# Transformer layer: causal attention with relative bias, block-quantised gated feed-forward

A Trainium2 kernel in raw Bass, and a series of changes to it. Each change is traced through the code, then its result is given.

The kernel runs sixteen attention heads in two-head passes; each head is cut into twenty key-by-query groups, and `steps` unrolls them into slots that PE, ACT, DVE and Pool each walk in their own program order. PE fills `st`, `mx`, `misc` and `ov` in PSUM; ACT takes exponentials and evacuates, DVE forms low parts, row maxima and normalised outputs, Pool applies the band factors and some low parts, and SP moves the query and key weights, the shuffled query and key parts and the values. The single bank `misc` is shared by projections, spread maxima and output transposes, and `misc_free` makes PE wait for the last reader of the preceding event. A tail loop of four passes then does the output projection, two layer norms, the block quantisation and the gated feed-forward, storing each result from `res`. Order between engines is kept by counting semaphores, and most thresholds in the passes and the tail come from `at` or from the loop index.

## The inputs

The reference program's inputs, by name, type and shape:

~~~text
L0_attn_x: float32 [1, 2048, 128]
L0_attn_Wq: float32 [16, 128, 64]
L0_attn_Wk: float32 [16, 128, 64]
L0_attn_Wv: float32 [16, 128, 64]
L0_attn_Wp: float32 [1024, 128]
L0_attn_bp: float32 [128]
L0_attn_rel_table: float32 [33, 16]
L0_ffn_w_gate: float32 [352, 128]
L0_ffn_w_up: float32 [352, 128]
L0_ffn_w_down: float32 [128, 352]
~~~

## The kernel

This version passes the check below. Parts that the changes do not touch are left out, as marked.

~~~python
from contextlib import ExitStack
import concourse.bass as bass
from concourse import mybir
F32 = mybir.dt.float32
F16 = mybir.dt.float16
BF16 = mybir.dt.bfloat16
I32 = mybir.dt.int32
ALU = mybir.AluOpType
ACT = mybir.ActivationFunctionType
AX = mybir.AxisListType
RMAX = bass.bass_isa.ReduceOp.max
P = 128
T = 2048
C = 128
H = 16
D = 64
I = 352
BLOCK = 16
MAX_REL = 16
NT = T // P
NC4 = T // 512
NCH = T // 256
BAND = P + MAX_REL
VW = 2 * D + 2
BIG = 2.0 ** 100
EPS = 1e-5
GROUPS = []
for _c in range(NCH):
    _tiles = [(j, 256) for j in range(2 * _c + 1)] + [(2 * _c + 1, 128)]
    for _a in range(0, len(_tiles), 4):
        GROUPS.append((_c, [(j, 256 * n, w) for n, (j, w) in enumerate(_tiles[_a:_a + 4])]))
NG = len(GROUPS)
LAST_GROUP = [max(g for g in range(NG) if GROUPS[g][0] == c) for c in range(NCH)]
def group_columns(g):
    _, tiles = GROUPS[g]
    return tiles[-1][1] + tiles[-1][2]
def band_regions(g):
    c, tiles = GROUPS[g]
    out = []
    for j, col, _ in tiles:
        if j == 2 * c:
            out.append((col, BAND, 0))
        if j == 2 * c + 1:
            out.append((col, P, 0))
        if j == 2 * c - 1:
            out.append((col, MAX_REL, P))
    return out
BANDED = [g for g in range(NG) if band_regions(g)]
N_BAND = sum(len(band_regions(g)) for g in range(NG))
def bands_through(g):
    return sum(len(band_regions(x)) for x in range(g + 1))
def max_items():
    pieces = [(i, n) for i in range(NT) for n in range((i + 1) // 4)]
    items = []
    for a, b in zip(pieces[::2], pieces[1::2]):
        items.append(([(a[0], 512 * a[1], 512, 0), (b[0], 512 * b[1], 512, 512)], [4 * a[0] + a[1], 4 * b[0] + b[1]]))
    for tiles, keys, pitch in (((2, 6), 384, 512), ((10, 14), 384, 512), ((1, 5, 9, 13), 256, 256), ((0, 4, 8, 12), 128, 128)):
        items.append(([(i, 512 * ((i + 1) // 4), keys, pitch * n) for n, i in enumerate(tiles)],
                      [4 * i + (i + 1) // 4 for i in tiles]))
    return items
MAX_ITEMS = max_items()
NM = len(MAX_ITEMS)
MAX_SLOT = {}
_n = 0
for _s in range(3, 17):
    for _k in range(2 if _s >= 13 else 1):
        MAX_SLOT.setdefault(_s, []).append(_n)
        _n += 1
assert _n == NM
PROJ_SLOT = {0: [0], 1: [1], 2: [2], 3: [3]}
MB_SLOT = {17: [0], 18: [1], 19: [2, 3]}
M16_SLOT = 16
LAG = 3
POOL_LO = {g for g in range(NG) if g in (2, 4, 6, 9, 12, 14, 17)}
def lows_through(g, pool):
    return sum(1 for x in range(g + 1) if (x in POOL_LO) == pool)
def misc_events(u, heads=10 ** 9):
    h, s = divmod(u, NG)
    prep = h + 1 < heads
    out = [("proj", h + 1, c) for c in PROJ_SLOT.get(s, []) if prep]
    mbs = [("mb", h + 1, c) for c in MB_SLOT.get(s, []) if prep]
    out += mbs[:1]
    hh, g = divmod(u - LAG - 1, NG)
    if g in LAST_GROUP and hh % 2 == 1:
        out.append(("tr", hh, LAST_GROUP.index(g)))
    return out + mbs[1:]
def event_before(u, n, heads):
    if n:
        return misc_events(u, heads)[n - 1]
    u -= 1
    while not misc_events(u, heads):
        u -= 1
    return misc_events(u, heads)[-1]
def layer_kernel(nc, x, wq, wk, wv, wp, bp, rel_table, w_gate, w_up, w_down, out):
    band_dram = nc.dram_tensor("band_scratch", (2, H, P * (BAND + 1)), F32, kind="Internal").ap()
    with ExitStack() as ctx:
        def sb(name, shape, dt=F32):
            return ctx.enter_context(nc.sbuf_tensor(name, shape, dt))
        def pb(name, cols):
            return ctx.enter_context(nc.psum_tensor(name, [P, cols], F32))
        def sem(name):
            return ctx.enter_context(nc.semaphore(name))
        st = [pb("scoresT0", 1024), pb("scoresT1", 1024)]
        mx = pb("max_scores", 1024)
        ov = pb("out_acc", 512)
        misc = pb("misc", 512)
# ... lines 107 to 165 left out
        def ot(pair):
            v = vo[:].rearrange("p (q two) n -> p q (two n)", two=2)
            return v[:, bass.ds(pair, 1), 0:T].rearrange("p q n -> p (q n)")
        x_in, w_in, wv_in, t_in, small_in = sem("x_in"), sem("w_in"), sem("wv_in"), sem("t_in"), sem("small_in")
        consts = sem("consts")
# ... lines 171 to 174 left out
        v_ready, v_hi, v_lo = sem("v_ready"), sem("v_hi"), sem("v_lo")
        wquant, wt_ready, wt_done = sem("wquant"), sem("wt_ready"), sem("wt_done")
        dve = sem("dve_chain")
        w_loaded = [sem("w_loaded0"), sem("w_loaded1")]
        v_loaded = [sem("v_loaded0"), sem("v_loaded1")]
        proj_ready, qk_hi, qk_lo = sem("proj_ready"), sem("qk_hi_done"), sem("qk_lo_done")
        shuf = [sem(f"shuffled{c}") for c in range(NC4)]
        mx_filled, mx_reduced, m16_ready = sem("mx_filled"), sem("mx_reduced"), sem("m16_ready")
        mxt_ready = sem("mxt_ready")
        mb_ready, mb_done = sem("mb_ready"), sem("mb_done")
        st_ready, exp_done, hi_done = sem("st_ready"), sem("exp_done"), sem("hi_done")
        band_done, lo_dve, lo_pool = sem("band_done"), sem("lo_dve"), sem("lo_pool")
        pv_done, rden_ready, norm_done = sem("pv_done"), sem("rden_ready"), sem("norm_done")
        tr_ready, tr_done = sem("tr_ready"), sem("tr_done")
        out_sem = sem("out_sem")
        mv_rd = sem("mv_rd")
        rstd_free = sem("rstd_free")
        y_ps, y_sb, yt_ps, x1_rd, var_rd, std_rd = (sem(n) for n in ("y_ps", "y_sb", "yt_ps", "x1_rd", "var_rd", "std_rd"))
        xq_rd, xqt_ps, xqt_rd, gu_ps, silu_rd, hid_rd, hq_rd, hqt_ps, hqt_rd, z_ps, fin_rd = (
            sem(n) for n in ("xq_rd", "xqt_ps", "xqt_rd", "gu_ps", "silu_rd", "hid_rd", "hq_rd", "hqt_ps", "hqt_rd",
                             "z_ps", "fin_rd"))
        def at(i, h, per, k):
            return i * (2 * per) + (h * per + k)
        def held(eng, value):
            if not isinstance(value, int):
                eng.compute_val(value)
            return value
        def load_w(sp, i, h):
            p = h % 2
            for n, w in enumerate((wq, wk)):
                src = w[bass.ds(i * 2 + h, 1), :, :].rearrange("o c d -> (o c) d")
                sp.dma_start(wqk[p][:, D * n:D * n + D], src).then_inc(w_loaded[p], 16)
        def shuffle(sp, i, h):
            p = h % 2
            parts = [held(sp, at(i, h, NC4, c + 1)) for c in range(NC4)]
            free = held(sp, at(i, h - 1, NG, 0)) if h else 0
            for c in range(NC4):
                cols = slice(512 * c, 512 * c + 512)
                sp.wait_ge(qk_lo, parts[c])
                if h:
                    sp.wait_ge(st_ready, free)
                for dst, src in ((ma[p][0:D], t_hi[0:D]), (ma[p][D:P], t_hi[0:D]), (sa[p][0:D], t_hi[D:P]),
                                 (sa[p][D:P], t_lo[D:P]), (mb[p][0:D], t_lo[0:D]), (sc[p][0:D], t_hi[D:P])):
                    sp.dma_start(dst[:, cols], src[:, cols]).then_inc(shuf[c], 16)
        def load_v(sp, i, h):
            p = h % 2
            if h >= 1:
                sp.wait_ge(pv_done, at(i, h - 1, NG, 0))
            src = v16[:, bass.ds(i * 2 + h, 1), :, :].rearrange("p o t w -> p (o t w)")
            sp.dma_start(vs[p][:, :], src).then_inc(v_loaded[p], 16)
        def misc_free(pe, i, event):
            kind, h, c = event
            if kind == "proj":
                pe.wait_ge(qk_lo, at(i, h, NC4, c + 1))
            elif kind == "mb":
                pe.wait_ge(mb_done, at(i, h, NC4, c + 1))
            else:
                pe.wait_ge(tr_done, i * NCH + ((h - 1) // 2 * NCH + c + 1))
        def project(pe, i, h, c):
            p = h % 2
            pe.wait_ge(w_loaded[p], i * 32 + (h // 2 + 1) * 32)
            pe.matmul(misc[:, 0:512], wqk[p][:], xt[:, 512 * c:512 * c + 512], start=True, stop=True).then_inc(proj_ready, 1)
        def max_fill(pe, i, h, n):
            p = h % 2
            segs, _ = MAX_ITEMS[n]
            for c in range(max(t for t, _, _, _ in segs) // 4 + 1):
                pe.wait_ge(shuf[c], i * 192 + 96 * (h + 1))
            if h or n:
                pe.wait_ge(mx_reduced, at(i, h, NM, n))
            for t, key, keys, col in segs:
                end = (t + 1) * P
                own = key <= t * P < key + keys
                beside = not own and key <= t * P - MAX_REL < key + keys
                last = pe.matmul(mx[:, col:col + keys], ma[p][:, t * P:t * P + P], sa[p][:, key:key + keys],
                                 start=True, stop=not (own or beside))
                if own:
                    a = max(key, t * P - MAX_REL) if t else 0
                    b0 = a - (t * P - MAX_REL)
                    last = pe.matmul(mx[:, col + a - key:col + end - key], idb[:],
# ... lines 254 to 261 left out
        def spread_max(pe, i, h, c):
            pe.wait_ge(m16_ready, at(i, h, 1, 1))
            for n in range(4):
                t = 4 * c + n
                last = pe.matmul(misc[:, P * n:P * n + P], m16[:, t:t + 1].to_broadcast([P, P]), id16[:],
                                 start=True, stop=True)
            last.then_inc(mb_ready, 1)
        def scores(pe, i, h, g):
            p, b = h % 2, g % 2
            c, tiles = GROUPS[g]
            if h or g >= 2:
                pe.wait_ge(exp_done, at(i, h, NG, g - 1))
            for n in range(c // 2 + 1):
                pe.wait_ge(shuf[n], i * 192 + 96 * (h + 1))
            pe.wait_ge(mb_done, at(i, h, NC4, c // 2 + 1))
            for j, col, w in tiles:
                q0 = 256 * c + 256 - w
# ... lines 279 to 281 left out
                pe.matmul(o, sa[p][:, keys], ma[p][:, q0:q0 + w], start=True, stop=False)
                last = pe.matmul(o, sc[p][:, keys], mb[p][:, q0:q0 + w], start=False, stop=not diagonal)
                if diagonal:
                    last = pe.matmul(st[b][:, col:col + P], idb[:], mask_t[:], start=False, stop=True)
            last.then_inc(st_ready, 1)
        def weigh(pe, i, h, g):
            p, b = h % 2, g % 4
            c, tiles = GROUPS[g]
            first = g == 0 or GROUPS[g - 1][0] != c
            if first:
                pe.wait_ge(v_loaded[p], i * 16 + (h // 2 + 1) * 16)
                if h or c:
                    pe.wait_ge(norm_done, at(i, h, NCH, c))
            pe.wait_ge(hi_done, at(i, h, NG, g + 1))
            if g in POOL_LO:
                pe.wait_ge(lo_pool, at(i, h, lows_through(NG - 1, True), lows_through(g, True)))
            else:
                pe.wait_ge(lo_dve, at(i, h, lows_through(NG - 1, False), lows_through(g, False)))
            start = first
            for j, col, w in tiles:
                v_hi1 = vs[p][:, j * VW:j * VW + D + 1]
                v_low = vs[p][:, j * VW + D + 1:j * VW + 2 * D + 1]
                for n in range(w // P):
# ... lines 305 to 308 left out
                              skip_group_check=True)
                    start = False
                    pe.matmul(o, pl[b][:, col + P * n:col + P * n + P], v_hi1, start=False, stop=end,
                              skip_group_check=True)
                    last = pe.matmul(o[:, 0:D], ph[b][:, col + P * n:col + P * n + P], v_low, start=False, stop=end,
                                     skip_group_check=True)
            last.then_inc(pv_done, 1)
        def turn_out(pe, i, h, c):
            pe.wait_ge(norm_done, at(i, h, NCH, c + 1))
            for n in range(2):
                last = pe.transpose(misc[:, P * n:P * n + P], on[:, 2 * c + n, :], id32[:])
            last.then_inc(tr_ready, 1)
        def qk_high(act, i, h, c):
            act.wait_ge(proj_ready, at(i, h, NC4, c + 1))
            if h:
                act.wait_ge(shuf[c], i * 192 + 96 * h)
            act.activation(t_hi[:, 512 * c:512 * c + 512], misc[:, 0:512], ACT.Copy, scale=s_q).then_inc(qk_hi, 1)
        def keep_max(act, i, h, c):
            act.wait_ge(mb_ready, at(i, h, NC4, c + 1))
            if h:
                act.wait_ge(st_ready, at(i, h - 1, NG, 0))
            act.activation(mb[h % 2][D:P, 512 * c:512 * c + 512], misc[D:P, 0:512], ACT.Copy).then_inc(mb_done, 1)
        def keep_out(act, i, h, c):
            act.wait_ge(tr_ready, i * NCH + ((h - 1) // 2 * NCH + c + 1))
            act.activation(ot(i + (h - 1) // 2)[:, 256 * c:256 * c + 256], misc[:, 0:256], ACT.Copy).then_inc(tr_done, 1)
        def exps(act, i, h, g):
            act.wait_ge(st_ready, at(i, h, NG, g + 1))
            if h or g >= 4:
                act.wait_ge(pv_done, at(i, h, NG, g - 3))
            n = group_columns(g)
            act.activation(pr[:, g % 4, 0:n], st[g % 2][:, 0:n], ACT.Exp, scale=e_scale).then_inc(exp_done, 1)
        def prob_high(act, i, h, g):
            act.wait_ge(exp_done, at(i, h, NG, g + 1))
            if g in BANDED:
                act.wait_ge(band_done, at(i, h, N_BAND, bands_through(g)))
            n = group_columns(g)
            act.activation(ph[g % 4][:, 0:n], pr[:, g % 4, 0:n], ACT.Copy).then_inc(hi_done, 1)
        def band(pool, i, h, g):
            if g not in BANDED:
                return
            probs = held(pool, at(i, h, NG, g + 1))
            for col, w, b0 in band_regions(g):
                o = pr[:, g % 4, col:col + w]
                f = bias_factor[:, bass.ds(i * 2 + h, 1), b0:b0 + w].rearrange("p o n -> p (o n)")
                pool.wait_ge(bfac_ready, 1)
                pool.wait_ge(exp_done, probs)
                pool.tensor_tensor(o, o, f, ALU.mult).then_inc(band_done, 1)
        def prob_low(eng, i, h, g, done):
            eng.wait_ge(hi_done, at(i, h, NG, g + 1))
            n = group_columns(g)
            eng.tensor_tensor(pl[g % 4][:, 0:n], pr[:, g % 4, 0:n], ph[g % 4][:, 0:n], ALU.subtract).then_inc(done, 1)
        def qk_low(v, i, h, c):
            v.wait_ge(qk_hi, at(i, h, NC4, c + 1))
            cols = slice(512 * c, 512 * c + 512)
            v.scalar_tensor_tensor(t_lo[:, cols], misc[:, 0:512], s_q, t_hi[:, cols], ALU.mult, ALU.subtract)\
                .then_inc(qk_lo, 1)
        def max_reduce(v, i, h, n):
            segs, outs = MAX_ITEMS[n]
            v.wait_ge(mx_filled, at(i, h, NM, n + 1))
            keys, pitch = segs[0][2], segs[1][3]
            src = mx[:, 0:pitch * len(segs)].rearrange("p (s k) -> p s k", k=pitch)[:, :, 0:keys]
            flat = mxp[:].rearrange("p t n -> p (t n)")
            v.tensor_reduce(flat[:, outs[0]:outs[-1] + 1:outs[1] - outs[0]], src, AX.X, ALU.max).then_inc(mx_reduced, 1)
        def max_combine(v, i, h):
            v.wait_ge(mx_reduced, at(i, h, NM, NM))
            v.tensor_reduce(mxt[:], mxp[:], AX.X, ALU.max).then_inc(mxt_ready, 1)
            v.wait_ge(mxt_ready, at(i, h, 1, 1))
            if h:
                v.wait_ge(mb_ready, at(i, h, NC4, 0))
            v.tensor_scalar(m16[:], mxt[:], 2.0 ** -21, None, ALU.mult).then_inc(m16_ready, 1)
        def normalise(v, i, h, c):
            v.wait_ge(pv_done, at(i, h, NG, LAST_GROUP[c] + 1))
            o = ov[:, 0:2 * (D + 1)].rearrange("p (a d) -> p a d", a=2)
            if h or c:
                v.wait_ge(norm_done, at(i, h, NCH, c))
            v.reciprocal(rden[:].rearrange("p (a o) -> p a o", o=1), o[:, :, D:D + 1]).then_inc(rden_ready, 1)
            v.wait_ge(rden_ready, at(i, h, NCH, c + 1))
            if h >= 2:
                v.wait_ge(tr_ready, i * NCH + ((h - 2) // 2 * NCH + c + 1))
            v.scalar_tensor_tensor(on[:, 2 * c:2 * c + 2, D * (h % 2):D * (h % 2) + D], o[:, :, 0:D], un_v,
                                   rden[:].rearrange("p (a o) -> p a o", o=1).to_broadcast([P, 2, D]),
                                   ALU.mult, ALU.mult).then_inc(norm_done, 1)
        def lagged(u, lag):
            return divmod(u - lag, NG)
        def slot(engine, eng, i, u, begin=0, end=10 ** 9):
            h, s = divmod(u, NG)
            heads = -(-end // NG)
            here = u < end
            prep = here and h + 1 < heads
            old = lambda lag: begin <= u - lag < end
            events = [(n, e) for n, e in enumerate(misc_events(u, heads)) if e[0] != "tr" or old(LAG + 1)]
            items = MAX_SLOT.get(s, []) if prep else []
            if engine == "pe":
                def use_misc(n, e):
                    misc_free(eng, i, event_before(u, n, heads))
                    {"proj": project, "mb": spread_max, "tr": turn_out}[e[0]](eng, i, e[1], e[2])
                if here:
                    scores(eng, i, h, s)
                early = [(n, e) for n, e in events if (e[0], e[2]) != ("mb", 3)]
                for n, e in early:
                    use_misc(n, e)
                for n in items[:1]:
                    max_fill(eng, i, h + 1, n)
                if old(LAG):
                    weigh(eng, i, *lagged(u, LAG))
                for n in items[1:]:
                    max_fill(eng, i, h + 1, n)
                for n, e in events[len(early):]:
                    use_misc(n, e)
            elif engine == "act":
                if here:
                    exps(eng, i, h, s)
                if prep:
                    for c in PROJ_SLOT.get(s, []):
                        qk_high(eng, i, h + 1, c)
                if old(1):
                    prob_high(eng, i, *lagged(u, 1))
                for _, e in events:
                    if e[0] == "mb":
                        keep_max(eng, i, e[1], e[2])
                    if e[0] == "tr":
                        keep_out(eng, i, e[1], e[2])
            elif engine == "pool":
                if here:
                    band(eng, i, h, s)
                if old(1) and (u - 1) % NG in POOL_LO:
                    prob_low(eng, i, *lagged(u, 1), lo_pool)
            elif engine == "dve":
                if prep:
                    for c in PROJ_SLOT.get(s, []):
                        qk_low(eng, i, h + 1, c)
                for n in items[:1]:
                    max_reduce(eng, i, h + 1, n)
                if old(2) and (u - 2) % NG not in POOL_LO:
                    prob_low(eng, i, *lagged(u, 2), lo_dve)
                if old(LAG):
                    hh, g = lagged(u, LAG)
                    if g in LAST_GROUP:
                        normalise(eng, i, hh, LAST_GROUP.index(g))
                for n in items[1:]:
                    max_reduce(eng, i, h + 1, n)
                if prep and s == M16_SLOT:
                    max_combine(eng, i, h + 1)
        def steps(engine, eng):
            for u in range(LAG + 1):
                slot(engine, eng, 0, u)
            with eng.Fori(0, H // 2 - 1) as i:
                for u in range(LAG + 1, LAG + 1 + 2 * NG):
                    slot(engine, eng, i, u)
            for u in range(LAG + 1, 2 * NG + LAG + 1):
                slot(engine, eng, H // 2 - 1, u, begin=0, end=2 * NG)
        def fp4(v, src, dst, a, b, n, link):
            nb = n // BLOCK
            blocks = lambda t: t[:, 0:n].rearrange("p (b e) -> p b e", e=BLOCK)
            wide = lambda t: t[:, 0:nb].rearrange("p (b o) -> p b o", o=1).to_broadcast([P, nb, BLOCK])
            link(v.tensor_reduce(amax[:, 0:nb], blocks(src), AX.X, ALU.max, apply_absolute_value=True))
            link(v.tensor_scalar(qscale[:, 0:nb], amax[:, 0:nb], 1.0 / 6.0, 1e-12, ALU.mult, ALU.max))
            link(v.reciprocal(amax[:, 0:nb], qscale[:, 0:nb]))
            link(v.tensor_scalar(qinv[:, 0:nb], amax[:, 0:nb], 1.0 - 2.0 ** -22, None, ALU.mult))
            link(v.tensor_tensor(blocks(a), blocks(src), wide(qinv), ALU.mult))
            link(v.tensor_scalar(b[:, 0:n].bitcast(I32), a[:, 0:n].bitcast(I32), 0x7F800000, None, ALU.bitwise_and))
            link(v.tensor_scalar(b[:, 0:n], b[:, 0:n], 1.0, 1.5 * 2.0 ** 22, ALU.max, ALU.mult))
            link(v.tensor_tensor(a[:, 0:n], a[:, 0:n], b[:, 0:n], ALU.add))
            link(v.tensor_tensor(a[:, 0:n], a[:, 0:n], b[:, 0:n], ALU.subtract))
            return lambda: v.tensor_tensor(blocks(dst), blocks(a), wide(qscale), ALU.mult)
        FP4_LINKS = 9
        block = ctx.enter_context(nc.Block())
        @block.sync
        def _(sp):
            sp.dma_start(xb[:], x[0].rearrange("(t p) c -> p t c", p=P)).then_inc(x_in, 16)
            load_w(sp, 0, 0)
            load_w(sp, 0, 1)
            sp.dma_start(wq_all.rearrange("c (h d) -> c h d", h=H), wq.rearrange("h c d -> c h d")).then_inc(w_in, 16)
            sp.dma_start(wk_all.rearrange("c (h d) -> c h d", h=H), wk.rearrange("h c d -> c h d")).then_inc(w_in, 16)
            sp.dma_start(wv_sb.rearrange("c (h d) -> c h d", h=H), wv.rearrange("h c d -> c h d")).then_inc(wv_in, 16)
            sp.wait_ge(consts, 1)
            rows = band_dram.rearrange("s h (p c) -> s h p c", c=BAND + 1)
            tiles = band_dram[:, :, 0:P * BAND].rearrange("s h (p c) -> s h p c", c=BAND)
            sp.dma_start(rows.rearrange("s h p c -> p (s h) c"),
                         zeros[:].rearrange("p (o c) -> p o c", o=1).to_broadcast([P, 2 * H, BAND + 1])).then_inc(zero_out, 16)
            sp.wait_ge(zero_out, 16)
            sp.wait_ge(band_row, 1)
            for s in range(2):
                vals = bands[0:H, MAX_REL * s:MAX_REL * s + MAX_REL].rearrange("h (o e) -> h o e", o=1)
                sp.dma_start(rows[s, :, :, s:s + MAX_REL], vals.to_broadcast([H, P, MAX_REL])).then_inc(band_out, 16)
            sp.wait_ge(band_out, 32)
            sp.dma_start(bias_factor[:], tiles[0].rearrange("h p c -> p h c")).then_inc(band_in, 16)
            sp.dma_start(pf[:, 0:H * BAND].rearrange("p (h c) -> p h c", h=H),
                         tiles[1].rearrange("h p c -> p h c")).then_inc(band_in, 16)
            shuffle(sp, 0, 0)
            sp.wait_ge(v_lo, 2 * NT)
            load_v(sp, 0, 0)
            with sp.Fori(0, H // 2 - 1) as i:
                for h in (1, 2):
                    shuffle(sp, i, h)
                    load_v(sp, i, h)
                    sp.wait_ge(proj_ready, at(i, h, NC4, 0))
                    load_w(sp, i, h + 1)
            shuffle(sp, H // 2 - 1, 1)
            load_v(sp, H // 2 - 1, 1)
            o = out[0].rearrange("(q t p) c -> q p t c", p=P, t=4)
            with sp.Fori(0, NC4) as q:
                sp.wait_ge(fin_rd, q + 1)
                sp.dma_start(o[bass.ds(q, 1)].rearrange("o p t c -> p (o t) c"),
                             res.rearrange("p (t c) -> p t c", t=4)).then_inc(out_sem, 16)
            sp.wait_ge(out_sem, 16 * NC4)
        @block.gpsimd
        def _(pool):
            pool.memset(zeros[:], 0.0).then_inc(consts, 1)
            pool.memset(id32[:], 0.0).then_inc(consts, 1)
            pool.wait_ge(consts, 2)
            pool.affine_select(out=id32[:], in_=id32[:], compare_op=ALU.not_equal, fill=1.0, base=0,
                               pattern=[[-1, P]], channel_multiplier=1).then_inc(consts, 1)
            pool.memset(pick[:], 0.0).then_inc(consts, 1)
            pool.memset(stat[:], 0.0).then_inc(consts, 1)
            pool.wait_ge(consts, 5)
            pool.affine_select(out=pick[:, 0:MAX_REL], in_=pick[:, 0:MAX_REL], compare_op=ALU.not_equal, fill=1.0,
                               base=-MAX_REL, pattern=[[1, MAX_REL]], channel_multiplier=1).then_inc(consts, 1)
            pool.wait_ge(consts, 6)
            pool.affine_select(out=pick[:, MAX_REL:], in_=pick[:, MAX_REL:], compare_op=ALU.not_equal, fill=1.0,
                               base=-1, pattern=[[-1, MAX_REL]], channel_multiplier=1).then_inc(consts, 1)
            pool.wait_ge(consts, 7)
            pool.affine_select(out=pick[:], in_=pick[:], compare_op=ALU.not_equal, fill=-1.0, base=0,
                               pattern=[[0, 2 * MAX_REL]], channel_multiplier=1).then_inc(consts, 1)
            pool.tensor_copy(idb[:], id32[:]).then_inc(consts, 1)
            pool.tensor_copy(id16[:], id32[:]).then_inc(consts, 1)
            pool.memset(mask_t[:], 0.0).then_inc(consts, 1)
            pool.memset(mask_q[:], 0.0).then_inc(consts, 1)
            pool.wait_ge(consts, 12)
            pool.affine_select(out=mask_t[:], in_=mask_t[:], compare_op=ALU.is_ge, fill=-BIG, base=0,
                               pattern=[[1, P]], channel_multiplier=-1).then_inc(consts, 1)
            pool.affine_select(out=mask_q[:], in_=mask_q[:], compare_op=ALU.is_ge, fill=-BIG, base=MAX_REL,
                               pattern=[[-1, BAND]], channel_multiplier=1).then_inc(consts, 1)
            pool.memset(mxp[:], -BIG).then_inc(consts, 1)
            pool.memset(wraw[:], 0.0).then_inc(consts, 1)
            pool.memset(v16[:, :, :, D:D + 1], 1.0).then_inc(consts, 1)
            pool.memset(v16[:, :, :, VW - 1:VW], 0.0).then_inc(consts, 1)
            pool.wait_ge(stat_ready, 5)
            pool.partition_all_reduce(big[:], stat[:], P, RMAX).then_inc(big_ready, 1)
            pool.wait_ge(v_ready, 2 * NT)
            pool.wait_ge(stat_ready, 5)
            for p in range(2):
                pool.memset(sc[p][D:P, :], -(2.0 ** 15)).then_inc(consts, 1)
            pool.wait_ge(bfac_ready, 1)
            steps("pool", pool)
        CONSTS_1 = 18
        @block.scalar
        def _(act):
            act.wait_ge(consts, 16)
            for n, w in enumerate((w_gate, w_up)):
                for t in range(3):
                    rows = min(P, I - P * t)
                    act.dma_start(wraw[0:rows, C * (3 * n + t):C * (3 * n + t) + C], w[P * t:P * t + rows, :]).then_inc(t_in, 16)
            act.dma_start(wraw[:, 6 * C:6 * C + I], w_down).then_inc(t_in, 16)
            act.dma_start(table[0:2 * MAX_REL + 1, :], rel_table).then_inc(small_in, 16)
            act.dma_start(wp_sb[:], wp.rearrange("(q p) c -> p q c", p=P)).then_inc(small_in, 16)
            act.dma_start(bp_sb[:], bp.rearrange("(o c) -> o c", o=1).to_broadcast([P, C])).then_inc(small_in, 16)
            for c in range(NC4):
                act.wait_ge(xt_ready, c + 1)
                act.activation(xt[:, 512 * c:512 * c + 512], st[c % 2][:, 0:512], ACT.Copy).then_inc(xt_done, 1)
            act.wait_ge(band_in, 32)
            act.activation(bias_factor[:], bias_factor[:], ACT.Exp).then_inc(bfac_ready, 1)
            act.wait_ge(scales_ready, 1)
            for n in range(2 * NT):
                t, half = divmod(n, 2)
                act.wait_ge(v_ready, n + 1)
                if n == 0:
                    act.wait_ge(consts, CONSTS_1)
                act.activation(v16[:, 8 * half:8 * half + 8, t, 0:D],
                               st[n % 2][:, 0:512].rearrange("p (h d) -> p h d", d=D), ACT.Copy, scale=s_v).then_inc(v_hi, 1)
            rest = I - 2 * P
            for n in range(4):
                act.wait_ge(wt_ready, min(n, 2) + 1)
                src, dst = ((st[0][:, 0:I], wgu[:, 0:I]), (st[1][:, 0:I], wgu[:, I:2 * I]),
                            (mx[:, 0:2 * C], wd[:, 0:2, :].rearrange("p k c -> p (k c)")),
                            (mx[0:rest, 2 * C:3 * C], wd[0:rest, 2, :]))[n]
                act.activation(dst, src, ACT.Copy).then_inc(wt_done, 1)
            for c in range(NC4):
                qk_high(act, 0, 0, c)
            for c in range(NC4):
                if c == 0:
                    act.wait_ge(v_ready, 2 * NT)
                keep_max(act, 0, 0, c)
            steps("act", act)
            with act.Fori(0, NC4) as q:
                act.wait_ge(y_ps, q + 1)
                act.activation(yt, st[0][:, 0:512], ACT.Copy).then_inc(y_sb, 1)
                act.wait_ge(var_rd, q * 2 + 1)
                act.activation(rstd[:], mv[:, :, 0], ACT.Sqrt).then_inc(std_rd, 1)
                act.wait_ge(xqt_ps, q + 1)
                act.activation(xqt, st[1][:, 0:512], ACT.Copy).then_inc(xqt_rd, 1)
                for t in range(4):
                    act.wait_ge(gu_ps, q * 4 + t + 1)
                    b = st[t % 2]
                    act.activation(hid[:, I * t:I * t + I], b[:, 0:I], ACT.Silu).then_inc(silu_rd, 1)
                for k in range(3):
                    rows = min(P, I - P * k)
                    act.wait_ge(hqt_ps, q * 3 + k + 1)
                    src = (st[0][:, 0:512], st[1][:, 0:512], mx[:, 0:512])[k]
                    act.activation(hqt[0:rows, 512 * k:512 * k + 512], src[0:rows], ACT.Copy).then_inc(hqt_rd, 1)
                act.wait_ge(var_rd, q * 2 + 2)
                act.activation(rstd[:], mv[:, :, 0], ACT.Sqrt).then_inc(std_rd, 1)
        @block.tensor
        def _(pe):
            pe.wait_ge(consts, 3)
            pe.wait_ge(x_in, 16)
            for c in range(NC4):
                if c >= 2:
                    pe.wait_ge(xt_done, c - 1)
# ... lines 618 to 622 left out
            pe.matmul(misc[0:H, 0:2 * MAX_REL], table[0:2 * MAX_REL + 1, :], pick[0:2 * MAX_REL + 1, :],
                      start=True, stop=True).then_inc(band_ps, 1)
            pe.wait_ge(xt_done, NC4)
            pe.wait_ge(wv_in, 16)
            for n in range(2 * NT):
                t, half = divmod(n, 2)
                if n >= 2:
                    pe.wait_ge(v_lo, n - 1)
                pe.matmul(st[n % 2][:, 0:512], xt[:, P * t:P * t + P], wv_sb[:, 512 * half:512 * half + 512],
                          start=True, stop=True).then_inc(v_ready, 1)
            pe.wait_ge(v_lo, 2 * NT)
            pe.wait_ge(wquant, 1)
            for n in range(3):
                for t in range(3):
                    w = min(P, I - P * t)
                    if n < 2:
                        last = pe.transpose(st[n][:, P * t:P * t + w], hq[0:w, C * (3 * n + t):C * (3 * n + t) + C],
                                            id32[0:w, 0:w])
                    else:
                        last = pe.transpose(mx[0:w, P * t:P * t + P], hq[:, 6 * C + P * t:6 * C + P * t + w], id32[:])
                last.then_inc(wt_ready, 1)
            pe.wait_ge(band_row, 1)
            for c in range(NC4):
                if c:
                    misc_free(pe, 0, ("proj", 0, c - 1))
                project(pe, 0, 0, c)
            pe.wait_ge(wt_done, 4)
            pe.wait_ge(bmax_ready, 1)
            pe.wait_ge(consts, CONSTS_1 + 2)
            for n in range(NM):
                max_fill(pe, 0, 0, n)
            for c in range(NC4):
                misc_free(pe, 0, ("mb", 0, c - 1) if c else ("proj", 0, NC4 - 1))
                spread_max(pe, 0, 0, c)
            steps("pe", pe)
            pe.wait_ge(exp_done, H * NG)
            pe.wait_ge(tr_done, H // 2 * NCH)
            pe.wait_ge(norm_done, H * NCH)
            with pe.Fori(0, NC4) as q:
                pe.wait_ge(hqt_rd, q * 3)
                for k in range(H // 2):
                    last = pe.matmul(st[0][:, 0:512], wp_sb[:, k, :],
                                     vo[:].rearrange("p (a two) n -> p a (two n)", two=2)[:, k, bass.ds(q * 512, 512)],
                                     start=(k == 0), stop=(k == H // 2 - 1))
                last.then_inc(y_ps, 1)
                pe.wait_ge(y_sb, q + 1)
                pe.wait_ge(x1_rd, q)
                for n in range(4):
                    last = pe.transpose(misc[:, P * n:P * n + P], yt[:, P * n:P * n + P], id32[:])
                last.then_inc(yt_ps, 1)
                pe.wait_ge(xq_rd, q + 1)
                for n in range(4):
                    last = pe.transpose(st[1][:, P * n:P * n + P], xq[:, P * n:P * n + P], id32[:])
                last.then_inc(xqt_ps, 1)
                pe.wait_ge(xqt_rd, q + 1)
                for t in range(4):
                    b = st[t % 2]
                    if t >= 2:
                        pe.wait_ge(hid_rd, q * 4 + t - 1)
                    pe.matmul(b[:, 0:I], xqt[:, P * t:P * t + P], wgu[:, 0:I], start=True, stop=True)
                    pe.matmul(b[:, 512:512 + I], xqt[:, P * t:P * t + P], wgu[:, I:2 * I], start=True, stop=True)\
                        .then_inc(gu_ps, 1)
                pe.wait_ge(hq_rd, q + 1)
                for k in range(3):
                    rows = min(P, I - P * k)
                    dst = (st[0][:, 0:512], st[1][:, 0:512], mx[:, 0:512])[k]
                    for t in range(4):
                        last = pe.transpose(dst[0:rows, P * t:P * t + P], hq[:, I * t + P * k:I * t + P * k + rows], id32[:])
                    last.then_inc(hqt_ps, 1)
                pe.wait_ge(hqt_rd, q * 3 + 3)
                for t in range(4):
                    for k in range(3):
# ... lines 695 to 699 left out
        def _(v):
            n_links = [0]
            def link(ins):
                n_links[0] += 1
                ins.then_inc(dve, 1)
                v.wait_ge(dve, n_links[0])
# ... lines 706 to 737 left out
            v.wait_ge(scales_ready, 1)
            v.wait_ge(xt_ready, NC4)
            link(v.tensor_tensor(xb[:], xb[:], bp_sb[:].rearrange("p (o c) -> p o c", o=1).to_broadcast([P, NT, C]),
                                 ALU.add))
# ... lines 742 to 748 left out
            for n in range(2 * NT):
                t, half = divmod(n, 2)
                v.wait_ge(v_hi, n + 1)
                heads = slice(8 * half, 8 * half + 8)
# ... lines 753 to 757 left out
            v.wait_ge(wquant, 1)
            for c in range(NC4):
                qk_low(v, 0, 0, c)
            for n in range(NM):
# ... lines 762 to 764 left out
            v.wait_ge(tr_done, H // 2 * NCH)
            v.wait_ge(pv_done, H * NG)
            base = n_links[0]
            def ln_stats(q, k, tlink):
                for t in range(4):
                    tlink(v.bn_stats(bn[:, t, :], res[:, C * t:C * t + C]))
                v.memset(rstd[:], 0.0).then_inc(rstd_free, 1)
                for t in range(4):
                    v.bn_aggr(mv[:, t, :], bn[:, t, :]).then_inc(mv_rd, 1)
                v.wait_ge(mv_rd, q * 8 + 4 * k)
                v.wait_ge(rstd_free, q * 2 + k)
                tlink(v.tensor_copy(rstd[:], mv[:, :, 0]))
                tlink(v.tensor_scalar(mv[:, :, 1], mv[:, :, 1], EPS, None, ALU.add))
                tlink(v.reciprocal(mv[:, :, 0], mv[:, :, 1]))
                tlink(v.tensor_copy(mv[:, :, 1], rstd[:]))
                v.sem_inc(var_rd, 1)
                v.wait_ge(std_rd, q * 2 + k)
            def ln_apply(dst, tlink):
                for t in range(4):
                    tlink(v.tensor_scalar(dst[:, C * t:C * t + C], res[:, C * t:C * t + C], mv[:, t, 1:2],
                                          rstd[:, t:t + 1], ALU.subtract, ALU.mult))
            TAIL_LINKS = 2 * (8 + 4) + 2 + 2 * FP4_LINKS
            with v.Fori(0, NC4) as q:
                count = [0]
                def tlink(ins):
                    count[0] += 1
                    ins.then_inc(dve, 1)
                    v.wait_ge(dve, q * TAIL_LINKS + (base + count[0]))
                v.wait_ge(yt_ps, q + 1)
                v.wait_ge(out_sem, q * 16)
                tlink(v.tensor_tensor(res.rearrange("p (t c) -> p t c", t=4), misc[:, 0:512].rearrange("p (t c) -> p t c", t=4),
                                      xb[:, bass.ds(q * 4, 4), :], ALU.add))
                ln_stats(q, 1, tlink)
                ln_apply(x1, tlink)
                v.sem_inc(x1_rd, 1)
                v.wait_ge(xqt_ps, q)
                fp4(v, x1, xq, qa, qb, 4 * C, tlink)().then_inc(xq_rd, 1)
                v.wait_ge(xq_rd, q + 1)
                for t in range(4):
                    v.wait_ge(silu_rd, q * 4 + t + 1)
                    h = hid[:, I * t:I * t + I]
                    v.tensor_tensor(h, h, st[t % 2][:, 512:512 + I], ALU.mult).then_inc(hid_rd, 1)
                v.wait_ge(hid_rd, q * 4 + 4)
                fp4(v, hid, hq, qa, qb, 4 * I, tlink)().then_inc(hq_rd, 1)
                v.wait_ge(z_ps, q + 1)
                tlink(v.tensor_tensor(res, x1, ov[:, 0:512], ALU.add))
                ln_stats(q, 2, tlink)
                for t in range(4):
                    c = slice(C * t, C * t + C)
                    tlink(v.tensor_scalar(res[:, c], res[:, c], mv[:, t, 1:2], rstd[:, t:t + 1], ALU.subtract, ALU.mult))
                v.sem_inc(fin_rd, 1)
                assert count[0] == TAIL_LINKS, count
_INS = ['L0_attn_x', 'L0_attn_Wq', 'L0_attn_Wk', 'L0_attn_Wv', 'L0_attn_Wp', 'L0_attn_bp', 'L0_attn_rel_table',
        'L0_ffn_w_gate', 'L0_ffn_w_up', 'L0_ffn_w_down']
_OUTS = [((1, T, C), 'float32')]
def kernel(**inputs):
# ... lines 821 to 826 left out
    for name in _INS:
        a = _np.ascontiguousarray(inputs[name])
        arrays[f"in_{name}_dram"] = a
        args.append(nc.dram_tensor(f"in_{name}_dram", a.shape, _mybir.dt.from_np(a.dtype), kind="ExternalInput").ap())
    for i, (shape, dtype) in enumerate(_OUTS):
        dt = _mybir.dt.from_np(_np.dtype(dtype))
        args.append(nc.dram_tensor(f"out_{i}_dram", shape, dt, kind="ExternalOutput").ap())
    layer_kernel(nc, *args)
    r = _run(nc, [arrays], core_ids=[0])
    got = tuple(r.results[0][f"out_{i}_dram"] for i in range(len(_OUTS)))
    return got[0]
~~~

## The check

Each version is built for the chip and then run in the instruction-level simulator with its race detector on. The run must end, and the outputs must be finite and agree with the reference within bounds. A version can fail by a data race (a PSUM bank conflict among them), a semaphore race, a deadlock, NaN or inf, wrong values, a read of memory that it has not written, or a refusal by the build. The simulator fills memory that was never written with NaN and refuses most reads of bytes that still belong to an earlier tile.

## Change 1, to the kernel above

~~~diff
--- before.py
+++ after.py
@@ -77,13 +77,11 @@
 def misc_events(u, heads=10 ** 9):
     h, s = divmod(u, NG)
     prep = h + 1 < heads
-    out = [("proj", h + 1, c) for c in PROJ_SLOT.get(s, []) if prep]
+    hh, g = divmod(u - LAG - 1, NG)
+    tr = [("tr", hh, LAST_GROUP.index(g))] if g in LAST_GROUP and hh % 2 == 1 and hh > 0 else []
     mbs = [("mb", h + 1, c) for c in MB_SLOT.get(s, []) if prep]
-    out += mbs[:1]
-    hh, g = divmod(u - LAG - 1, NG)
-    if g in LAST_GROUP and hh % 2 == 1:
-        out.append(("tr", hh, LAST_GROUP.index(g)))
-    return out + mbs[1:]
+    proj = [("proj", h + 1, c) for c in PROJ_SLOT.get(s, []) if prep]
+    return (tr + proj) if proj else mbs[:1] + tr + mbs[1:]
 def event_before(u, n, heads):
     if n:
         return misc_events(u, heads)[n - 1]
@@ -207,7 +205,7 @@
         def shuffle(sp, i, h):
             p = h % 2
             parts = [held(sp, at(i, h, NC4, c + 1)) for c in range(NC4)]
-            free = held(sp, at(i, h - 1, NG, 0)) if h else 0
+            free = held(sp, at(i, h - 1, NG, 1)) if h else 0
             for c in range(NC4):
                 cols = slice(512 * c, 512 * c + 512)
                 sp.wait_ge(qk_lo, parts[c])
@@ -219,7 +217,7 @@
         def load_v(sp, i, h):
             p = h % 2
             if h >= 1:
-                sp.wait_ge(pv_done, at(i, h - 1, NG, 0))
+                sp.wait_ge(pv_done, at(i, h - 1, NG, 1))
             src = v16[:, bass.ds(i * 2 + h, 1), :, :].rearrange("p o t w -> p (o t w)")
             sp.dma_start(vs[p][:, :], src).then_inc(v_loaded[p], 16)
         def misc_free(pe, i, event):
@@ -326,7 +324,7 @@
         def keep_max(act, i, h, c):
             act.wait_ge(mb_ready, at(i, h, NC4, c + 1))
             if h:
-                act.wait_ge(st_ready, at(i, h - 1, NG, 0))
+                act.wait_ge(st_ready, at(i, h - 1, NG, 1))
             act.activation(mb[h % 2][D:P, 512 * c:512 * c + 512], misc[D:P, 0:512], ACT.Copy).then_inc(mb_done, 1)
         def keep_out(act, i, h, c):
             act.wait_ge(tr_ready, i * NCH + ((h - 1) // 2 * NCH + c + 1))
@@ -418,15 +416,19 @@
             elif engine == "act":
                 if here:
                     exps(eng, i, h, s)
-                if prep:
-                    for c in PROJ_SLOT.get(s, []):
-                        qk_high(eng, i, h + 1, c)
+                projected = [e for _, e in events if e[0] == "proj"]
+                if projected:
+                    for _, e in events:
+                        if e[0] == "tr":
+                            keep_out(eng, i, e[1], e[2])
+                for e in projected:
+                    qk_high(eng, i, e[1], e[2])
                 if old(1):
                     prob_high(eng, i, *lagged(u, 1))
                 for _, e in events:
                     if e[0] == "mb":
                         keep_max(eng, i, e[1], e[2])
-                    if e[0] == "tr":
+                    if e[0] == "tr" and not projected:
                         keep_out(eng, i, e[1], e[2])
             elif engine == "pool":
                 if here:
@@ -507,11 +509,12 @@
             shuffle(sp, H // 2 - 1, 1)
             load_v(sp, H // 2 - 1, 1)
             o = out[0].rearrange("(q t p) c -> q p t c", p=P, t=4)
+            sp.sem_inc(out_sem, 16)
             with sp.Fori(0, NC4) as q:
                 sp.wait_ge(fin_rd, q + 1)
                 sp.dma_start(o[bass.ds(q, 1)].rearrange("o p t c -> p (o t) c"),
                              res.rearrange("p (t c) -> p t c", t=4)).then_inc(out_sem, 16)
-            sp.wait_ge(out_sem, 16 * NC4)
+            sp.wait_ge(out_sem, 16 * NC4 + 16)
         @block.gpsimd
         def _(pool):
             pool.memset(zeros[:], 0.0).then_inc(consts, 1)
@@ -659,7 +662,6 @@
             pe.wait_ge(tr_done, H // 2 * NCH)
             pe.wait_ge(norm_done, H * NCH)
             with pe.Fori(0, NC4) as q:
-                pe.wait_ge(hqt_rd, q * 3)
                 for k in range(H // 2):
                     last = pe.matmul(st[0][:, 0:512], wp_sb[:, k, :],
                                      vo[:].rearrange("p (a two) n -> p a (two n)", two=2)[:, k, bass.ds(q * 512, 512)],
@@ -791,13 +793,12 @@
                     ins.then_inc(dve, 1)
                     v.wait_ge(dve, q * TAIL_LINKS + (base + count[0]))
                 v.wait_ge(yt_ps, q + 1)
-                v.wait_ge(out_sem, q * 16)
+                v.wait_ge(out_sem, q * 16 + 16)
                 tlink(v.tensor_tensor(res.rearrange("p (t c) -> p t c", t=4), misc[:, 0:512].rearrange("p (t c) -> p t c", t=4),
                                       xb[:, bass.ds(q * 4, 4), :], ALU.add))
                 ln_stats(q, 1, tlink)
                 ln_apply(x1, tlink)
                 v.sem_inc(x1_rd, 1)
-                v.wait_ge(xqt_ps, q)
                 fp4(v, x1, xq, qa, qb, 4 * C, tlink)().then_inc(xq_rd, 1)
                 v.wait_ge(xq_rd, q + 1)
                 for t in range(4):
~~~

The change reorders the `misc` events and ACT's matching copies, raises three head-level wait thresholds by one, pre-increments `out_sem` with its waits shifted to match, and drops the tail waits on `hqt_rd` and `xqt_ps`. Two things are to be checked: whether every reuse of `misc` follows the last read of its preceding event, and whether the remaining tail waits order each rewrite of `st[0]` and `xq`.

With `hh > 0`, a `tr` event shares a slot with a `proj` event only at `u` = 43 of a loop pass, and the list there is `tr(1, 7)`, `proj(3, 3)`. PE waits on `qk_lo` for `proj(3, 2)` before the turn and on `tr_done` at `8 * i + 8` before the projection. ACT issues `keep_out` ahead of `qk_high`, the same order, and `qk_low` waits for `qk_hi`, posted behind `keep_out` on ACT's FIFO. At `u` = 17, `event_before` reaches `u` = 3 and finds `proj(1, 3)`, the real last user. Every reuse of `misc` follows its reads.

In the tail, PE leaves pass `q - 1` through `pe.wait_ge(hqt_rd, q * 3 + 3)`, which there demands 3q, so `st[0]` is free. For `xq`, PE passed `xqt_rd` in pass `q - 1` only after ACT saw `xqt_ps`; `yt_ps` at `q + 1` comes later and DVE waits for it.

The raised thresholds name group 0 of head `h - 1`: its `scores` need SP work up to `shuffle(h - 1)`, and its `weigh` needs SP work up to `shuffle(h)`, issued before `load_v(h)`. `out_sem` starts at 16, so `q * 16 + 16` still means `q` stores.

Verdict: it passes the check.

Result: the version passed the check.

## Change 2, to the kernel above

~~~diff
--- before.py
+++ after.py
@@ -646,7 +646,7 @@
                 if c:
                     misc_free(pe, 0, ("proj", 0, c - 1))
                 project(pe, 0, 0, c)
-            pe.wait_ge(wt_done, 4)
+            pe.wait_ge(wt_done, 3)
             pe.wait_ge(bmax_ready, 1)
             pe.wait_ge(consts, CONSTS_1 + 2)
             for n in range(NM):
~~~

The change lowers PE's wait on `wt_done` before the first `max_fill` from four to three. Two things are to be checked: whether ACT's fourth weight copy has finished reading `mx` before `max_fill` first writes there, and whether the last block of `wd` is written before the tail's matmuls read it.

ACT's fourth weight copy reads `mx[0:rest, 2 * C:3 * C]`, partitions 0 to 95 of columns 256 to 383, and posts the fourth `wt_done`. A wait for three can pass while that copy is still reading. The first `max_fill` has further waits, though: its segments are query tiles 3 and 4, so it waits for `shuf[0]` and `shuf[1]` at 96.

Those counts come from `shuffle(sp, 0, 0)`, which first waits for `qk_lo`. DVE posts `qk_lo` after waiting for `qk_hi`, and ACT posts `qk_hi` from `qk_high(act, 0, 0, c)`, written after the four weight copies. The Trainium skill's PSUM page says the ScalarE queue is strict FIFO, so the fourth copy is over before the shuffle begins, and PE's next write to `mx` waits for shuffled chunks 0 and 1. The `project` calls that feed `qk_high` precede the changed wait, so no circle forms.

The last block, `wd[0:rest, 2, :]`, is written by that same copy. Ahead of the tail loop PE waits for `exp_done` at 320, posted by exponentials far behind the copy on ACT, so every tail matmul follows it.

Verdict: it passes the check.

Result: the version passed the check.

## Change 3, on top of change 1

~~~diff
--- before.py
+++ after.py
@@ -668,7 +668,6 @@
                                      start=(k == 0), stop=(k == H // 2 - 1))
                 last.then_inc(y_ps, 1)
                 pe.wait_ge(y_sb, q + 1)
-                pe.wait_ge(x1_rd, q)
                 for n in range(4):
                     last = pe.transpose(misc[:, P * n:P * n + P], yt[:, P * n:P * n + P], id32[:])
                 last.then_inc(yt_ps, 1)
~~~

The change removes PE's wait on `x1_rd` ahead of the `yt` transposes in the tail loop. Two things are to be checked: whether the residual add of the previous iteration has finished reading `misc` before these transposes overwrite it, and whether in the first iteration `misc` is free of the reads made by `keep_out`.

In the tail one instruction reads `misc`: the DVE `tensor_tensor` that adds `xb` into `res`. It goes through `tlink`, so DVE waits for its completion before issuing anything more. Later in the same pass DVE issues the last operation of the first `fp4`, which posts `xq_rd`. PE's `pe.wait_ge(xq_rd, q + 1)` stands after the `yt` transposes and before the `xq` transposes; in pass `q - 1` it demands `q`. PE therefore enters pass `q` only after the add of pass `q - 1` has finished with `misc`, and the removed wait asked for nothing further.

At `q` = 0 the removed line waited for 0. What guards the first pass is `pe.wait_ge(tr_done, H // 2 * NCH)` ahead of the loop, a count of 64. Each of the eight two-head passes has eight `turn_out` calls and eight `keep_out` calls: at `u` = 43 beside a projection the early loop makes the copy and `not projected` keeps the later loop from repeating it. The sixty-fourth increment is thus the last `keep_out`, and the readers of earlier `misc` events were awaited by `misc_free`.

Verdict: it passes the check.

Result: the version passed the check.

## Change 4, to the kernel above

~~~diff
--- before.py
+++ after.py
@@ -219,7 +219,7 @@
         def load_v(sp, i, h):
             p = h % 2
             if h >= 1:
-                sp.wait_ge(pv_done, at(i, h - 1, NG, 0))
+                sp.wait_ge(pv_done, at(i, h - 1, NG, 1))
             src = v16[:, bass.ds(i * 2 + h, 1), :, :].rearrange("p o t w -> p (o t w)")
             sp.dma_start(vs[p][:, :], src).then_inc(v_loaded[p], 16)
         def misc_free(pe, i, event):
@@ -326,7 +326,7 @@
         def keep_max(act, i, h, c):
             act.wait_ge(mb_ready, at(i, h, NC4, c + 1))
             if h:
-                act.wait_ge(st_ready, at(i, h - 1, NG, 0))
+                act.wait_ge(st_ready, at(i, h - 1, NG, 1))
             act.activation(mb[h % 2][D:P, 512 * c:512 * c + 512], misc[D:P, 0:512], ACT.Copy).then_inc(mb_done, 1)
         def keep_out(act, i, h, c):
             act.wait_ge(tr_ready, i * NCH + ((h - 1) // 2 * NCH + c + 1))
~~~

The change raises the `pv_done` threshold in `load_v` and the `st_ready` threshold in `keep_max` by one, so each also waits for the first group of head `h - 1`. Two things are to be checked: whether `weigh` can post that `pv_done` without needing anything SP issues after `load_v`, and whether `scores` can post that `st_ready` without needing the waiting `keep_max`.

`load_v` for head `h` now waits for the `pv_done` that `weigh` posts for group 0 of head `h - 1`, at slot 3 of that head. Ahead of it PE runs `project` for head `h`, which needs `load_w` of head `h`, issued by SP after `load_v` of head `h - 1` or in the preamble. PE also runs `max_fill` item 0 of head `h`, which needs `shuf[0]` and `shuf[1]`; SP issues `shuffle` of head `h` just before this `load_v`. `weigh` itself needs `v_loaded` of head `h - 1`, an earlier load. Nothing comes from behind the waiting line, so SP is released.

`keep_max` for head `h` runs in slots 17 to 19 of head `h - 1`, and its new count asks for `scores` of group 0, in slot 0 of that head. Those scores wait for `mb_done` at `at(i, h - 1, NC4, 1)`, a copy made one head earlier. PE also issues them before the `spread_max` whose `mb_ready` this `keep_max` already awaits. The higher counts add no circle, and both only delay the overwrites of `vs` and `mb`.

Verdict: it passes the check.

Result: the version passed the check.

## Change 5, on top of change 3

~~~diff
--- before.py
+++ after.py
@@ -428,7 +428,7 @@
                 for _, e in events:
                     if e[0] == "mb":
                         keep_max(eng, i, e[1], e[2])
-                    if e[0] == "tr" and not projected:
+                    if e[0] == "tr":
                         keep_out(eng, i, e[1], e[2])
             elif engine == "pool":
                 if here:
~~~

The change drops the `not projected` condition, so the later loop in ACT's branch of `slot` calls `keep_out` for every `tr` event. Two things are to be checked: whether `tr_done` rises exactly once for each `turn_out`, and whether `misc` still holds the transposed output whenever `keep_out` copies it into `ot`.

At `u` = 43 of a loop pass `events` holds `("tr", 1, 7)` and `("proj", 3, 3)`, so `projected` is not empty. ACT's first loop calls `keep_out`, then come `qk_high` and `prob_high`, and the later loop calls `keep_out` again. One `turn_out` raises `tr_done` twice, nine per loop pass instead of eight.

In the first pass, between the two calls PE sees `tr_done` at `8 * i + 8` and `project` overwrites `misc`; `qk_high` waited for that projection. The second copy therefore puts projection values into `ot`, a fault that would show in the final outputs.

An ordering fault is met earlier, in the first pass. DVE's `qk_low` for chunk 3 waits only for `qk_hi`, posted by `qk_high`, and reads `misc[:, 0:512]`. The second `keep_out`, two ACT instructions behind that `qk_high`, waits only for a `tr_ready` count already reached and reads `misc[:, 0:256]`. No semaphore orders these reads of one 2 KiB bank on all partitions. The Trainium skill's PSUM page counts two engines on one bank and quadrant as a collision, reads included.

Verdict: it fails with a data race.

Result: the version failed with a data race.

~~~text
PsumBankConflict: PSUM bank conflict (core 0): DVE READ(misc) and the earlier Activation READ(misc) both use PSUM bank 7, partitions 0-31, and nothing orders them: the earlier instruction is Activation instruction #175 and engine DVE is only synchronized with Activation instructions through #173. Two engines may not access one 2048-byte PSUM bank within the same 32-partition quadrant at the same time, reads included and whether or not their bytes overlap (here partitions 0-127 on Activation and 0-127 on DVE): the bank is one single-ported RAM per partition and the hardware does not arbitrate. On trn2 the NEFF runs to completion and NRT reports TRAINIUM_NC_ERROR_TYPE_PSUM_COLLISION (NRT_EXEC_COMPLETED_WITH_ERR, code 1004), a colliding read can return corrupted data and a colliding Activation or DVE write is mostly dropped; measured for every pairing of a PE write, an Activation read or write and a DVE read or write in one block, clean across quadrants and across banks. Order the two with a semaphore wait, or put them on different banks. (neuron-cc's scheduler fences such pairs, in a pass concourse does not run; Tile serializes the accesses to each PSUM bank.)
[cut]
~~~
